# A change to a kernel

A Trainium2 kernel in Tile for eight cores. Each change is traced through the code before it is run; then its result is given, and at the end why.

## The inputs

From the reference program:

~~~python
kernel_name = 'mk_sandwich_d1_jaxref_r4_2d3a0d'
~~~

The reference program's inputs, by name, type and shape, before any split over the cores:

~~~text
L0_attn_x: bfloat16 [4, 1024, 512]
L0_attn_Wq: bfloat16 [512, 512]
L0_attn_Wv: bfloat16 [512, 512]
L0_attn_Wo: bfloat16 [512, 512]
L0_attn_Wg: bfloat16 [512, 512]
L0_attn_ln_gamma: bfloat16 [512]
L0_attn_ln_beta: bfloat16 [512]
L0_attn_beta: bfloat16 [16]
L0_ffn_gate_w: bfloat16 [512, 1536]
L0_ffn_up_w: bfloat16 [512, 1536]
L0_ffn_down_w: bfloat16 [1536, 512]
L0_ffn_gate_scale: bfloat16 [1536]
L0_ffn_up_scale: bfloat16 [1536]
L0_ffn_down_scale: bfloat16 [512]
~~~

## The kernel

This version passes the check below.

~~~python
import numpy as np
from concourse import mybir
from concourse.libnrt import (
    PhysicalAddress,
    get_dma_mask_from_physical,
    logical_to_physical_core_id,
)
P = 128
D = 512
H = 16
T = 512
NT = 4
HT = 256
EPS = 1e-5
BF = mybir.dt.bfloat16
F32 = mybir.dt.float32
I32 = mybir.dt.int32
ALU = mybir.AluOpType
ACTF = mybir.ActivationFunctionType
AX = mybir.AxisListType
GROUPS = [list(range(8))]
WN = ("Wv", "Wq", "Wg", "Wo")
def input_shard_spec():
    ab = ("core_a", "core_b")
    spec = {
        "L0_attn_x": (ab, "hbm", None),
        "L0_ffn_gate_w": (ab, "hbm"),
        "L0_ffn_up_w": (ab, "hbm"),
        "L0_ffn_down_w": (ab, "hbm"),
        "L0_ffn_down_scale": ("hbm",),
    }
    for n in WN:
        spec[f"L0_attn_{n}"] = (ab, "hbm")
    spec["L0_attn_Wo"] = (("core_a", "core_b", "hbm"), None)
    return spec
def _target(arm, rank):
    lg = arm.logical
    phys = logical_to_physical_core_id(lg - lg % 8 + rank, arm.node_id_4, trn_type="TRN2")
    pa = PhysicalAddress.from_phys(phys, node_id=arm.node_id_4)
    return pa, get_dma_mask_from_physical(arm.pa.phys, phys)
def kernel(tc, ins, outs):
    nc = tc.nc
    V, S, G, TE = nc.vector, nc.scalar, nc.gpsimd, nc.tensor
    ET = mybir.EngineType
    x = ins["L0_attn_x"]
    out = outs[0][:, :, :].flatten_outer_dims()
    cst = np.zeros((P, 2 * P + 21), np.float32)
    cst[:, 0:P] = np.eye(P)
    cst[:, P : 2 * P] = np.eye(P)[::-1]
    for q in range(4):
        cst[q * 32 : (q + 1) * 32, 2 * P + q] = 1.0
    cst[0:64, 2 * P + 4] = np.repeat([384.0, 256.0, 128.0, 0.0], 16)
    cst[0:64, 2 * P + 5 :] = np.tile(np.eye(H), (4, 1))
    cst_d = nc.inline_tensor(cst.astype(mybir.dt.np(BF)), name="cst")
    with (
        tc.sbuf_pool(name="sb", bufs=1) as sb,
        tc.sbuf_pool(name="wk", bufs=4) as wk,
        tc.psum_pool(name="pt", bufs=2) as pt,
        tc.psum_pool(name="pv", bufs=4) as pv,
        tc.psum_pool(name="pm", bufs=2) as pm,
    ):
        with tc.manual_schedule(engines={ET.Pool, ET.DVE, ET.PE, ET.Activation, ET.SP}):
            wTs = [sb.tile([P, 8, HT], BF, name=f"wT{k}") for k in range(5)]
            s0r = sb.tile([P, 4], F32, name="s0r")
            wf = [sb.tile([P, 8, 768], BF, name=f"wf{k}") for k in range(3)]
            recv = [sb.tile([P, 8, D], BF, name=f"recv{j}") for j in range(NT)]
            G.memset(s0r[:], 0.0)
            own = [sb.tile([P, 2, D], BF, name=f"own{h}") for h in range(2)]
            wn = [sb.tile([P, HT], BF, name=f"wn{k}") for k in range(3)]
            wno = sb.tile([64, D], BF, name="wno")
            ids = sb.tile([P, 2 * P + 21], BF, name="ids")
            ident, rev = ids[:, 0:P], ids[:, P : 2 * P]
            sel64 = ids[0:64, 2 * P + 5 :]
            qsel, e64 = ids[:, 2 * P : 2 * P + 4], ids[0:64, 2 * P + 4 : 2 * P + 5]
            be64 = sb.tile([64, 1], F32, name="be64")
            be16 = sb.tile([P, H], BF, name="be16")
            beta = ins["L0_attn_beta"]
            wsh = sb.tile([P, 3, 768], BF, name="wsh")
            ds_bc = sb.tile([P, HT], BF, name="ds_bc")
            rows = sb.tile([32, P], BF, name="rows")
            def load_own(h):
                nc.sync.dma_start(
                    out=own[h][:],
                    in_=x[0, h * HT : (h + 1) * HT, :].rearrange("(j p) d -> p j d", p=P),
                )
            load_own(0)
            S.dma_start(out=ids[:], in_=cst_d[:, :])
            nc.sync.dma_start(out=wn[0][:], in_=ins["L0_attn_Wv"][:, :])
            nc.sync.dma_start(out=be16[:], in_=beta[:].partition_broadcast(P))
            load_own(1)
            for k in (1, 2):
                nc.sync.dma_start(out=wn[k][:], in_=ins[f"L0_attn_{WN[k]}"][:, :])
            nc.sync.dma_start(out=wno[:], in_=ins["L0_attn_Wo"][:, :])
            for k, n in enumerate(("gate", "up")):
                nc.sync.dma_start(out=wsh[:, k, :], in_=ins[f"L0_ffn_{n}_w"][:, :])
            nc.sync.dma_start(
                out=wsh[:, 2, :].rearrange("p (s f) -> p s f", s=3),
                in_=ins["L0_ffn_down_w"][:, :].rearrange("(s p) f -> p s f", p=P),
            )
            nc.sync.dma_start(out=ds_bc[:], in_=ins["L0_ffn_down_scale"][:].partition_broadcast(P))
            half = sb.tile([P, 4], F32, name="half")
            V.memset(half[:], 0.5)
            mhalf = sb.tile([P, 2], F32, name="mhalf")
            V.memset(mhalf[:], -0.5)
            epsn = sb.tile([P, 1], F32, name="epsn")
            V.memset(epsn[:], -EPS)
            avg = sb.tile([P, 2], BF, name="avg")
            V.memset(avg[:, 0:1], -1.0 / D)
            V.memset(avg[:, 1:2], 1.0 / D)
            nmean = sb.tile([P, P], BF, name="nmean")
            V.memset(nmean[:], -1.0 / D)
            warm = sb.tile([P, D], BF, name="warm")
            V.memset(warm[:], 0.0)
            tab = sb.tile([P, 1], F32, name="tab")
            S.activation(tab[:], half[:, 0:1], ACTF.Silu)
            for k, n in ((24, "attn_ln_gamma"), (28, "attn_ln_beta"), (0, "ffn_gate_scale"), (12, "ffn_up_scale")):
                r = ins[f"L0_{n}"][:].rearrange("(j p) -> j p", p=P)
                S.dma_start(out=rows[k : k + r.shape[0], :], in_=r)
            pw = pm.tile([P, D], F32, name="mm")
            for _ in range(4):
                TE.matmul(pw[:], warm[:, 0:P], warm[:], start=True, stop=True)
            xn = [sb.tile([P, 2, D], BF, name=f"xn{h}") for h in range(2)]
            xnT = [sb.tile([P, 4, HT], BF, name=f"xnT{h}") for h in range(2)]
            ret = [sb.tile([P, 4, HT], F32, name=f"ret{h}") for h in range(2)]
            p_t = [sb.tile([P, 4, HT], BF, name=f"p{h}") for h in range(2)]
            p2 = [sb.tile([P, 4, HT], BF, name=f"pp{h}") for h in range(2)]
            g_t = [sb.tile([P, 4, HT], BF, name=f"g{h}") for h in range(2)]
            o_t = [sb.tile([P, 4, HT], BF, name=f"o{h}") for h in range(2)]
            zb = [[sb.tile([P, D], BF, name=f"zb{h}{j}") for j in range(2)] for h in range(2)]
            tmp = [sb.tile([P, 2, D], BF, name=f"tmp{h}") for h in range(2)]
            x2 = [sb.tile([P, 2, D], BF, name=f"x2{h}") for h in range(2)]
            x2n = [sb.tile([P, 2, D], BF, name=f"x2n{h}") for h in range(2)]
            x2T = [sb.tile([P, 4, HT], BF, name=f"x2T{h}") for h in range(2)]
            fu = [sb.tile([P, 12, HT], BF, name=f"fu{h}") for h in range(2)]
            stage = [sb.tile([P, D], BF, name=f"stage{j}") for j in range(NT)]
            wt1 = [sb.tile([P, HT], BF, name=f"wt1{k}") for k in range(5)]
            vec = sb.tile([P, 32], F32, name="vec")
            def small(w, name, dt=F32):
                return wk.tile([P, w], dt, name=name)
            def power(n, src, sign):
                y = wk.tile([P, 2], F32, name="ry")
                e = half if sign > 0 else mhalf
                G.tensor_tensor(y[:, 0:n], src, e[:, 0:n], ALU.pow)
                return y
            def wtile(k, d, m):
                return wTs[k][:, 2 * m + d // 2, (d % 2) * P : (d % 2 + 1) * P]
            def wo(k, m):
                return wTs[k][:, :, m * 64 : (m + 1) * 64]
            with tc.collective(
                replica_groups=GROUPS,
                shared_outs=[w[:] for w in (*wTs, s0r, *wf, *recv)],
                sems=5 + 1 + 3 + NT,
            ) as cc:
                sem_w, sem_s, sem_f, sem_o = cc.sems[0:5], cc.sems[5], cc.sems[6:9], cc.sems[9:]
                def gather(dst, src, sem):
                    inc = cc.remote_dma_broadcast_einops(
                        dst, src, remote_sem=sem, repeat="R p f -> S p R f"
                    )
                    cc.wait_inc(sem, inc, acquire=[dst])
                def w_transpose(k):
                    ps = pt.tile([P, 2, P], BF, name="tp")
                    for d in range(2):
                        TE.transpose(ps[:, d, :], wn[k][:, d * P : (d + 1) * P], ident)
                    if k == 0:
                        V.tensor_copy(wt1[k][:], ps[:].rearrange("p a b -> p (a b)"))
                    else:
                        S.activation(wt1[k][:], ps[:].rearrange("p a b -> p (a b)"), ACTF.Copy)
                def wo_transpose():
                    ps = pt.tile([P, 4, 64], BF, name="tp")
                    for m in range(4):
                        TE.transpose(ps[:, m, :], wno[:, m * P : (m + 1) * P], ident[0:64, 0:64])
                    for k, c in ((3, 24), (4, 28)):
                        V.tensor_tensor(
                            wt1[k][:].rearrange("p (m o) -> p m o", m=4), ps[:],
                            vec[:, c : c + 4].unsqueeze(2).to_broadcast([P, 4, 64]), ALU.mult,
                        )
                def w_gather(k):
                    gather(wTs[k][:], wt1[k][:], sem_w[k])
                def bn(src):
                    st = small(6, "st")
                    V.bn_stats(out=st[:], in_=src)
                    return st
                def clip(dst, src):
                    V.tensor_scalar(dst, src, -1.0, 1.0, ALU.mult, ALU.add)
                    V.tensor_scalar(
                        dst, dst, float(np.finfo(np.float32).tiny),
                        float(np.float32(1.0 - 1e-9)), ALU.max, ALU.min,
                    )
                def transp(ps, src, j):
                    for d in range(4):
                        TE.transpose(ps[:, d, j, :], src[:, j, d * P : (d + 1) * P], ident)
                pr64 = sb.tile([64, 1], F32, name="pr64")
                lam64 = sb.tile([64, 1], F32, name="lam64")
                L64 = sb.tile([64, 1], F32, name="L64")
                lam = sb.tile([P, 4], F32, name="lam")
                powT = sb.tile([64, P], BF, name="powT")
                mv = [wk.tile([P, 2, 2], F32, name="mv") for _ in range(2)]
                va = [small(2, "va") for _ in range(2)]
                def norm(dst, src, mean, r):
                    V.tensor_scalar(dst, src, mean, r, ALU.subtract, ALU.mult)
                def aggr(h, sts):
                    for j in range(2):
                        V.bn_aggr(out=mv[h][:, j, :], in_=sts[j][:])
                    V.tensor_scalar(va[h][:], mv[h][:, :, 1], EPS, None, ALU.add)
                    return power(2, va[h][:], -1)
                def norm_x(h, rs):
                    for j in range(2):
                        norm(xn[h][:, j, :], own[h][:, j, :], mv[h][:, j, 0:1], rs[:, j : j + 1])
                def x_transpose(h):
                    for a in range(2):
                        ps = (pt if h else pv).tile([P, 2, 2, P], BF, name="tp" if h else "vq")
                        for j in range(2):
                            for d in range(2):
                                TE.transpose(
                                    ps[:, d, j, :], xn[h][:, j, (2 * a + d) * P : (2 * a + d + 1) * P], ident
                                )
                        S.activation(
                            xnT[h][:, 2 * a : 2 * a + 2, :], ps[:].rearrange("p d j t -> p d (j t)"), ACTF.Copy
                        )
                bs64 = sb.tile([64, H], F32, name="bs64")
                sts = [[bn(own[0][:, 0, :])], []]
                V.tensor_tensor(bs64[:], be16[0:64, :], sel64, ALU.mult)
                V.tensor_reduce(out=be64[:], in_=bs64[:], op=ALU.add, axis=AX.X)
                G.tensor_tensor(pr64[:], half[0:64, 0:1], be64[:], ALU.pow)
                for k in range(3):
                    w_transpose(k)
                w_gather(0)
                pw = pm.tile([P, D], F32, name="mm")
                for _ in range(4):
                    TE.matmul(pw[:], warm[:, 0:P], warm[:], start=True, stop=True)
                sts[0].append(bn(own[0][:, 1, :]))
                rs0 = aggr(0, sts[0])
                clip(lam64[:], pr64[:])
                G.tensor_tensor(L64[:], lam64[:], e64, ALU.pow)
                S.activation(powT[:, 0:1], L64[:], ACTF.Copy)
                w_gather(1)
                w_gather(2)
                for j in range(2):
                    sts[1].append(bn(own[1][:, j, :]))
                rs1 = aggr(1, sts[1])
                bsel = sb.tile([P, 4, 4], F32, name="bsel")
                bet = sb.tile([P, 4], F32, name="bet")
                V.tensor_tensor(
                    bsel[:], be16[:].rearrange("p (m q) -> p m q", q=4),
                    qsel.unsqueeze(1).to_broadcast([P, 4, 4]), ALU.mult,
                )
                V.tensor_reduce(out=bet[:], in_=bsel[:], op=ALU.add, axis=AX.X)
                G.tensor_tensor(lam[:], half[:], bet[:], ALU.pow)
                lb = lam64[:].to_broadcast([64, P - 1])
                V.tensor_tensor_scan(powT[:, 1:P], lb, lb, L64[:], ALU.mult, ALU.bypass)
                psv = pt.tile([P, 32], BF, name="tp")
                TE.transpose(psv[:], rows[:], ident[0:32, 0:32])
                V.tensor_copy(vec[:], psv[:])
                norm_x(0, rs0)
                psw = pt.tile([P, 64], BF, name="tp")
                TE.transpose(psw[:], powT[:], ident[0:64, 0:64])
                wde = sb.tile([P, 64], BF, name="wde")
                V.tensor_copy(wde[:], psw[:])
                psr_ = pt.tile([P, 64], F32, name="tp")
                TE.matmul(psr_[:], rev, wde[:], start=True, stop=True)
                norm_x(1, rs1)
                x_transpose(0)
                wo_transpose()
                wdec = sb.tile([P, NT, H], BF, name="wdec")
                V.tensor_copy(wdec[:].rearrange("p j h -> p (j h)"), psr_[:])
                psA = pv.tile([P, 4, H], F32, name="vq")
                for d in range(4):
                    for j in range(NT):
                        TE.matmul(
                            psA[:, d, :], xn[j // 2][:, j % 2, d * P : (d + 1) * P], wdec[:, j, :],
                            start=(j == 0), stop=(j == NT - 1),
                        )
                Asb = sb.tile([P, 4, H], BF, name="Asb")
                V.tensor_copy(Asb[:], psA[:])
                psS = pv.tile([P, 4, 4], F32, name="vq")
                for m in range(4):
                    for d in range(4):
                        TE.matmul(
                            psS[:, m, :], wtile(0, d, m), Asb[:, d, 4 * m : 4 * m + 4],
                            start=(d == 0), stop=(d == 3),
                        )
                ssel = sb.tile([P, 4, 4], F32, name="ssel")
                s0w = sb.tile([P, 4], F32, name="s0w")
                V.tensor_tensor(
                    ssel[:], psS[:], qsel.unsqueeze(1).to_broadcast([P, 4, 4]), ALU.mult
                )
                V.tensor_reduce(out=s0w[:], in_=ssel[:], op=ALU.add, axis=AX.X)
                for arm in tc.SwitchCoreId([ET.Pool], n=256):
                    r = arm.logical % 8
                    if r % 2 == 0:
                        pa, mask = _target(arm, r + 1)
                        cc.remote_dma(
                            s0r[:], s0w[:], remote_sem=sem_s,
                            pid=pa.pnc, routing_id=pa.rid, dma_engine_mask=mask & -mask,
                        )
                    else:
                        cc.wait_inc(sem_s, 1, acquire=[s0r[:]])
                w_gather(3)
                w_gather(4)
                clip(lam[:], lam[:])
                qA = sb.tile([P, 3, 768], BF, name="qA")
                qW = [sb.tile([P, 768], BF, name=f"qW{k}") for k in range(3)]
                U16 = mybir.dt.uint16
                def quant(k):
                    a, w = qA[:, k, :], wsh[:, k, :]
                    V.tensor_scalar(a.bitcast(U16), w.bitcast(U16), 0x7F80, None, ALU.bitwise_and)
                    V.tensor_scalar(a, a, 2.0**-6, 24.0, ALU.max, ALU.mult)
                    V.tensor_tensor(w, w, a, ALU.add)
                    V.tensor_tensor(qW[k][:], w, a, ALU.subtract)
                    if k == 2:
                        q3 = qW[k][:].rearrange("p (s f) -> p s f", s=3)
                        V.tensor_tensor(q3, q3, ds_bc[:].unsqueeze(1).to_broadcast([P, 3, HT]), ALU.mult)
                    gather(wf[k][:], qW[k][:], sem_f[k])
                def proj(ps, k, h, m):
                    for d in range(4):
                        TE.matmul(ps, wtile(k, d, m), xnT[h][:, d, :], start=(d == 0), stop=(d == 3))
                pvq = [[None] * 4 for _ in range(2)]
                def vq(h, m):
                    pvq[h][m] = pv.tile([P, 2, HT], F32, name="vq")
                    proj(pvq[h][m][:, 0, :], 0, h, m)
                    proj(pvq[h][m][:, 1, :], 1, h, m)
                def scan(h, m):
                    V.tensor_tensor_scan(
                        ret[h][:, m, :], lam[:, m : m + 1].to_broadcast([P, HT]), pvq[h][m][:, 0, :],
                        ret[0][:, m, HT - 1 : HT] if h else s0r[:, m : m + 1], ALU.mult, ALU.add,
                    )
                def pmul(h, m):
                    V.tensor_tensor(p_t[h][:, m, :], ret[h][:, m, :], pvq[h][m][:, 1, :], ALU.mult)
                def psq(h, mm):
                    S.activation(
                        p2[h][:, 2 * mm : 2 * mm + 2, :], p_t[h][:, 2 * mm : 2 * mm + 2, :], ACTF.Square
                    )
                def gproj(h, mm):
                    pg = pm.tile([P, 2, HT], F32, name="mm")
                    for q in range(2):
                        proj(pg[:, q, :], 2, h, 2 * mm + q)
                    S.activation(g_t[h][:, 2 * mm : 2 * mm + 2, :], pg[:], ACTF.Silu)
                def pstats(h):
                    pst = pt.tile([P, 2, 2], F32, name="tp")
                    for k, src in ((0, p_t[h]), (1, p2[h])):
                        for j in range(2):
                            for m in range(4):
                                TE.matmul(
                                    pst[:, j, k : k + 1], src[:, m, j * P : (j + 1) * P], avg[:, k : k + 1],
                                    start=(m == 0), stop=(m == 3),
                                )
                    return pst
                def psmall(pst):
                    nmu, mu2, sv = small(2, "nmu"), small(2, "mu2"), small(2, "sv")
                    V.tensor_copy(nmu[:], pst[:, :, 0])
                    for j in range(2):
                        c = slice(j, j + 1)
                        V.scalar_tensor_tensor(mu2[:, c], nmu[:, c], nmu[:, c], epsn[:], ALU.mult, ALU.add)
                    for j in range(2):
                        c = slice(j, j + 1)
                        V.tensor_scalar(sv[:, c], pst[:, j, 1:2], mu2[:, c], EPS, ALU.subtract, ALU.max)
                    return sv, power(2, sv[:], 1)
                def outproj(k, src, j, dst, last=True):
                    for m in range(4):
                        TE.matmul(
                            dst.rearrange("p (r o) -> p r o", r=8), src[:, m, j * P : (j + 1) * P], wo(k, m),
                            start=(m == 0), stop=(last and m == 3),
                        )
                def zbeta(h, j):
                    pz = pm.tile([P, D], F32, name="mm")
                    outproj(4, g_t[h], j, pz[:])
                    S.activation(zb[h][j][:], pz[:], ACTF.Copy)
                def means(h):
                    pc = pt.tile([P, HT], F32, name="tp")
                    for m in range(4):
                        TE.matmul(pc[:], nmean[:], p_t[h][:, m, :], start=(m == 0), stop=(m == 3))
                    return pc
                def center(h, mm, pc):
                    c = wk.tile([P, 2, HT], BF, name="c1")
                    b = slice(2 * mm, 2 * mm + 2)
                    V.tensor_tensor(c[:], p_t[h][:, b, :], pc[:].unsqueeze(1).to_broadcast([P, 2, HT]), ALU.add)
                    V.tensor_tensor(o_t[h][:, b, :], c[:], g_t[h][:, b, :], ALU.mult)
                def zproj(h, j):
                    pz = pm.tile([P, D], F32, name="mm")
                    outproj(3, o_t[h], j, pz[:], last=False)
                    return pz
                def zdiag(h, j, pz, dev):
                    dg = wk.tile([P, P], BF, name="dg")
                    V.tensor_scalar(dg[:], ident, dev[:, j : j + 1], None, ALU.mult)
                    TE.matmul(pz[:], dg[:], zb[h][j][:], start=False, stop=True)
                class Z:
                    def __init__(self, h, j, pz, sv):
                        self.h, self.j, self.pz, self.sv = h, j, pz, sv
                    def stats(self):
                        self.st = bn(self.pz[:])
                    def r1(self):
                        self.mv = small(2, "zmv")
                        V.bn_aggr(out=self.mv[:], in_=self.st[:])
                        vz = small(1, "vz")
                        V.scalar_tensor_tensor(
                            vz[:], self.sv[:, self.j : self.j + 1], EPS, self.mv[:, 1:2], ALU.mult, ALU.add
                        )
                        self.rz = power(1, vz[:], -1)
                    def add(self):
                        h, j = self.h, self.j
                        sm, sq = small(1, "sm"), small(1, "sq")
                        V.scalar_tensor_tensor(
                            tmp[h][:, j, :], self.pz[:], self.rz[:, 0:1], own[h][:, j, :],
                            ALU.mult, ALU.add, accum_out=sm[:],
                        )
                        jk = wk.tile([P, D], BF, name="jk")
                        S.activation(jk[:], tmp[h][:, j, :], ACTF.Square, scale=D**-0.5, accum_out=sq[:])
                        self.sm, self.sq = sm, sq
                    def mean2(self):
                        self.m = small(1, "zm")
                        m2 = small(1, "zm2")
                        V.tensor_scalar(self.m[:], self.sm[:], 1.0 / D, None, ALU.mult)
                        V.scalar_tensor_tensor(
                            m2[:], self.m[:], self.m[:, 0:1], epsn[:], ALU.mult, ALU.add
                        )
                        self.m2 = m2
                    def r2(self):
                        self.v2 = small(1, "v2")
                        V.tensor_scalar(self.v2[:], self.sq[:], self.m2[:], EPS, ALU.subtract, ALU.max)
                        self.rx = power(1, self.v2[:], -1)
                    def norm(self):
                        h, j = self.h, self.j
                        norm(x2n[h][:, j, :], tmp[h][:, j, :], self.m[:, 0:1], self.rx[:, 0:1])
                    def resid(self):
                        h, j = self.h, self.j
                        nmc = small(1, "nmc")
                        V.scalar_tensor_tensor(
                            nmc[:], self.mv[:, 0:1], -1.0, self.rz[:, 0:1], ALU.mult, ALU.mult
                        )
                        S.activation(x2[h][:, j, :], tmp[h][:, j, :], ACTF.Identity, bias=nmc[:, 0:1])
                def ffn(h, i):
                    pgu = pv.tile([P, 2, HT], F32, name="vq")
                    for k in range(2):
                        for d in range(4):
                            TE.matmul(
                                pgu[:, k, :],
                                wf[k][:, 2 * d + i // 6, (i % 6) * P : (i % 6 + 1) * P],
                                x2T[h][:, d, :], start=(d == 0), stop=(d == 3),
                            )
                    gt = wk.tile([P, HT], BF, name="gt")
                    S.activation(gt[:], pgu[:, 0, :], ACTF.Silu, scale=vec[:, i : i + 1])
                    V.scalar_tensor_tensor(
                        fu[h][:, i, :], pgu[:, 1, :], vec[:, 12 + i : 13 + i], gt[:], ALU.mult, ALU.mult
                    )
                def down(h, j):
                    py = (pm if h else pt).tile([P, D], F32, name="mm" if h else "tp")
                    for i in range(12):
                        q, s = i // 3, i % 3
                        TE.matmul(
                            py[:].rearrange("p (h f) -> p h f", h=2),
                            fu[h][:, i, j * P : (j + 1) * P],
                            wf[2][:, 2 * q : 2 * q + 2, s * HT : (s + 1) * HT],
                            start=(i == 0), stop=(i == 11),
                        )
                    return py
                class Y:
                    def __init__(self, h, j):
                        self.h, self.j = h, j
                        self.py = down(h, j)
                    def stats(self):
                        self.st = bn(self.py[:])
                    def r(self):
                        self.mv = small(2, "ymv")
                        V.bn_aggr(out=self.mv[:], in_=self.st[:])
                        v = small(1, "yv")
                        V.tensor_scalar(v[:], self.mv[:, 1:2], EPS, None, ALU.add)
                        self.ry = power(1, v[:], -1)
                    def fin(self):
                        h, j = self.h, self.j
                        jj = 2 * h + j
                        yn = wk.tile([P, D], BF, name="yn")
                        norm(yn[:], self.py[:], self.mv[:, 0:1], self.ry[:, 0:1])
                        V.tensor_tensor(stage[jj][:], yn[:], x2[h][:, j, :], ALU.add)
                        self.send()
                    def fin_split(self):
                        h, j = self.h, self.j
                        jj = 2 * h + j
                        yn = wk.tile([P, D], BF, name="yn")
                        nb = small(1, "nb")
                        V.scalar_tensor_tensor(
                            nb[:], self.mv[:, 0:1], -1.0, self.ry[:, 0:1], ALU.mult, ALU.mult
                        )
                        norm(yn[:, 0:HT], self.py[:, 0:HT], self.mv[:, 0:1], self.ry[:, 0:1])
                        S.activation(
                            yn[:, HT:D], self.py[:, HT:D], ACTF.Identity, bias=nb[:, 0:1], scale=self.ry[:, 0:1]
                        )
                        V.tensor_tensor(stage[jj][:, 0:HT], yn[:, 0:HT], x2[h][:, j, 0:HT], ALU.add)
                        V.tensor_tensor(stage[jj][:, HT:D], yn[:, HT:D], x2[h][:, j, HT:D], ALU.add)
                        self.send()
                    def send(self):
                        jj = 2 * self.h + self.j
                        for arm in tc.SwitchCoreId([ET.Pool], n=256):
                            r = arm.logical % 8
                            pa, mask = _target(arm, 0)
                            cc.remote_dma(
                                recv[jj][:, r, :], stage[jj][:], remote_sem=sem_o[jj],
                                pid=pa.pnc, routing_id=pa.rid, dma_engine_mask=mask,
                            )
                            if r == 0:
                                cc.wait_inc(sem_o[jj], 4 * 16 + 4 * 8, acquire=[recv[jj][:]])
                psx = [None, None]
                def x2_transpose(h, j):
                    psx = (pm if h else pt).tile([P, 4, P], BF, name="mm" if h else "tp")
                    for d in range(4):
                        TE.transpose(psx[:, d, :], x2n[h][:, j, d * P : (d + 1) * P], ident)
                    if j == 0:
                        S.activation(x2T[h][:, :, 0:P], psx[:], ACTF.Copy)
                    else:
                        V.tensor_copy(x2T[h][:, :, P:HT], psx[:])
                quant(0)
                for m in range(4):
                    vq(0, m)
                for mm in range(2):
                    gproj(0, mm)
                quant(1)
                x_transpose(1)
                zbeta(0, 0)
                for m in range(4):
                    scan(0, m)
                    pmul(0, m)
                    if m % 2:
                        psq(0, m // 2)
                pc = means(0)
                pst = pstats(0)
                zbeta(0, 1)
                center(0, 0, pc)
                sv, dev = psmall(pst)
                center(0, 1, pc)
                pz = [zproj(0, j) for j in range(2)]
                for j in range(2):
                    zdiag(0, j, pz[j], dev)
                z = [Z(0, j, pz[j], sv) for j in range(2)]
                for f in z:
                    f.stats()
                    f.r1()
                vq(1, 0)
                vq(1, 1)
                for f in z:
                    f.add()
                for mm in range(2):
                    gproj(1, mm)
                for f in z:
                    f.mean2()
                    f.r2()
                for j in range(2):
                    z[j].norm()
                    x2_transpose(0, j)
                scan(1, 0)
                pmul(1, 0)
                ffn(0, 0)
                z[0].resid()
                scan(1, 1)
                ffn(0, 1)
                z[1].resid()
                pmul(1, 1)
                psq(1, 0)
                vq(1, 2)
                ffn(0, 2)
                scan(1, 2)
                pmul(1, 2)
                vq(1, 3)
                ffn(0, 3)
                scan(1, 3)
                zbeta(1, 0)
                ffn(0, 4)
                pmul(1, 3)
                psq(1, 1)
                zbeta(1, 1)
                ffn(0, 5)
                quant(2)
                pc = means(1)
                ffn(0, 6)
                pst = pstats(1)
                center(1, 0, pc)
                ffn(0, 7)
                sv, dev = psmall(pst)
                center(1, 1, pc)
                ffn(0, 8)
                pz = [zproj(1, 0)]
                zdiag(1, 0, pz[0], dev)
                z = [Z(1, 0, pz[0], sv)]
                ffn(0, 9)
                z[0].stats()
                pz.append(zproj(1, 1))
                zdiag(1, 1, pz[1], dev)
                z.append(Z(1, 1, pz[1], sv))
                ffn(0, 10)
                z[0].r1()
                z[1].stats()
                z[1].r1()
                ffn(0, 11)
                for f in z:
                    f.add()
                for f in z:
                    f.mean2()
                    f.r2()
                y0 = Y(0, 0)
                y1 = Y(0, 1)
                for j in range(2):
                    z[j].norm()
                    x2_transpose(1, j)
                for f in z:
                    f.resid()
                y0.stats()
                y0.r()
                y0.fin()
                for i in range(12):
                    ffn(1, i)
                    if i == 1:
                        y1.stats()
                    if i == 2:
                        y1.r()
                    if i == 3:
                        y1.fin()
                y0 = Y(1, 0)
                y0.stats()
                y0.r()
                y0.fin()
                y1 = Y(1, 1)
                y1.stats()
                y1.r()
                y1.fin_split()
        ov = out.rearrange("(r j p) d -> j p r d", r=8, p=P)
        for arm in tc.SwitchCoreId([mybir.EngineType.SP], n=256):
            if arm.logical % 8 == 0:
                for j in range(NT):
                    nc.sync.dma_start(out=ov[j], in_=recv[j][:])
~~~

## The check

Each version is built for the chip and then run in the instruction-level simulator with its race detector on. The run must end, and the outputs must be finite and agree with the reference within bounds. A version can fail by a data race, a semaphore race, a deadlock, NaN or inf, wrong values, a read of memory that it has not written, or a refusal by the build. The simulator fills memory that was never written with NaN and refuses most reads of bytes that still belong to an earlier tile. Tile gives a tile its slot at its first write; tiles of one tag take their slots in the order in which the code first writes them, while other ready work may be reordered; a deadlock over slots is found when the kernel is built.

## Change 1, to the kernel above

~~~diff
--- before.py
+++ after.py
@@ -84,9 +84,9 @@
                     in_=x[0, h * HT : (h + 1) * HT, :].rearrange("(j p) d -> p j d", p=P),
                 )
             load_own(0)
+            S.dma_start(out=be16[:], in_=beta[:].partition_broadcast(P))
             S.dma_start(out=ids[:], in_=cst_d[:, :])
             nc.sync.dma_start(out=wn[0][:], in_=ins["L0_attn_Wv"][:, :])
-            nc.sync.dma_start(out=be16[:], in_=beta[:].partition_broadcast(P))
             load_own(1)
             for k in (1, 2):
                 nc.sync.dma_start(out=wn[k][:], in_=ins[f"L0_attn_{WN[k]}"][:, :])
@@ -218,25 +218,32 @@
                             xnT[h][:, 2 * a : 2 * a + 2, :], ps[:].rearrange("p d j t -> p d (j t)"), ACTF.Copy
                         )
                 bs64 = sb.tile([64, H], F32, name="bs64")
-                sts = [[bn(own[0][:, 0, :])], []]
+                def heat(n):
+                    pw = pm.tile([P, D], F32, name="mm")
+                    for _ in range(n):
+                        TE.matmul(pw[:], warm[:, 0:P], warm[:], start=True, stop=True)
                 V.tensor_tensor(bs64[:], be16[0:64, :], sel64, ALU.mult)
                 V.tensor_reduce(out=be64[:], in_=bs64[:], op=ALU.add, axis=AX.X)
                 G.tensor_tensor(pr64[:], half[0:64, 0:1], be64[:], ALU.pow)
+                sts = [[bn(own[0][:, 0, :])], []]
                 for k in range(3):
                     w_transpose(k)
                 w_gather(0)
-                pw = pm.tile([P, D], F32, name="mm")
-                for _ in range(4):
-                    TE.matmul(pw[:], warm[:, 0:P], warm[:], start=True, stop=True)
-                sts[0].append(bn(own[0][:, 1, :]))
-                rs0 = aggr(0, sts[0])
                 clip(lam64[:], pr64[:])
                 G.tensor_tensor(L64[:], lam64[:], e64, ALU.pow)
                 S.activation(powT[:, 0:1], L64[:], ACTF.Copy)
+                sts[0].append(bn(own[0][:, 1, :]))
+                rs0 = aggr(0, sts[0])
+                sts[1].append(bn(own[1][:, 0, :]))
+                lb = lam64[:].to_broadcast([64, P - 1])
+                V.tensor_tensor_scan(powT[:, 1:P], lb, lb, L64[:], ALU.mult, ALU.bypass)
+                psw = pt.tile([P, 64], BF, name="tp")
+                TE.transpose(psw[:], powT[:], ident[0:64, 0:64])
                 w_gather(1)
                 w_gather(2)
-                for j in range(2):
-                    sts[1].append(bn(own[1][:, j, :]))
+                sts[1].append(bn(own[1][:, 1, :]))
+                wde = sb.tile([P, 64], BF, name="wde")
+                V.tensor_copy(wde[:], psw[:])
                 rs1 = aggr(1, sts[1])
                 bsel = sb.tile([P, 4, 4], F32, name="bsel")
                 bet = sb.tile([P, 4], F32, name="bet")
@@ -246,23 +253,18 @@
                 )
                 V.tensor_reduce(out=bet[:], in_=bsel[:], op=ALU.add, axis=AX.X)
                 G.tensor_tensor(lam[:], half[:], bet[:], ALU.pow)
-                lb = lam64[:].to_broadcast([64, P - 1])
-                V.tensor_tensor_scan(powT[:, 1:P], lb, lb, L64[:], ALU.mult, ALU.bypass)
+                heat(2)
+                psr_ = pt.tile([P, 64], F32, name="tp")
+                TE.matmul(psr_[:], rev, wde[:], start=True, stop=True)
                 psv = pt.tile([P, 32], BF, name="tp")
                 TE.transpose(psv[:], rows[:], ident[0:32, 0:32])
-                V.tensor_copy(vec[:], psv[:])
-                norm_x(0, rs0)
-                psw = pt.tile([P, 64], BF, name="tp")
-                TE.transpose(psw[:], powT[:], ident[0:64, 0:64])
-                wde = sb.tile([P, 64], BF, name="wde")
-                V.tensor_copy(wde[:], psw[:])
-                psr_ = pt.tile([P, 64], F32, name="tp")
-                TE.matmul(psr_[:], rev, wde[:], start=True, stop=True)
-                norm_x(1, rs1)
-                x_transpose(0)
-                wo_transpose()
+                heat(4)
                 wdec = sb.tile([P, NT, H], BF, name="wdec")
                 V.tensor_copy(wdec[:].rearrange("p j h -> p (j h)"), psr_[:])
+                norm_x(0, rs0)
+                norm_x(1, rs1)
+                V.tensor_copy(vec[:], psv[:])
+                x_transpose(0)
                 psA = pv.tile([P, 4, H], F32, name="vq")
                 for d in range(4):
                     for j in range(NT):
@@ -285,6 +287,7 @@
                     ssel[:], psS[:], qsel.unsqueeze(1).to_broadcast([P, 4, 4]), ALU.mult
                 )
                 V.tensor_reduce(out=s0w[:], in_=ssel[:], op=ALU.add, axis=AX.X)
+                wo_transpose()
                 for arm in tc.SwitchCoreId([ET.Pool], n=256):
                     r = arm.logical % 8
                     if r % 2 == 0:
@@ -301,16 +304,21 @@
                 qA = sb.tile([P, 3, 768], BF, name="qA")
                 qW = [sb.tile([P, 768], BF, name=f"qW{k}") for k in range(3)]
                 U16 = mybir.dt.uint16
-                def quant(k):
+                def quant(k, e):
                     a, w = qA[:, k, :], wsh[:, k, :]
                     V.tensor_scalar(a.bitcast(U16), w.bitcast(U16), 0x7F80, None, ALU.bitwise_and)
-                    V.tensor_scalar(a, a, 2.0**-6, 24.0, ALU.max, ALU.mult)
-                    V.tensor_tensor(w, w, a, ALU.add)
-                    V.tensor_tensor(qW[k][:], w, a, ALU.subtract)
+                    yield
+                    e.tensor_scalar(a, a, 2.0**-6, 24.0, ALU.max, ALU.mult)
+                    yield
+                    e.tensor_tensor(w, w, a, ALU.add)
+                    yield
+                    e.tensor_tensor(qW[k][:], w, a, ALU.subtract)
                     if k == 2:
+                        yield
                         q3 = qW[k][:].rearrange("p (s f) -> p s f", s=3)
-                        V.tensor_tensor(q3, q3, ds_bc[:].unsqueeze(1).to_broadcast([P, 3, HT]), ALU.mult)
+                        e.tensor_tensor(q3, q3, ds_bc[:].unsqueeze(1).to_broadcast([P, 3, HT]), ALU.mult)
                     gather(wf[k][:], qW[k][:], sem_f[k])
+                    yield
                 def proj(ps, k, h, m):
                     for d in range(4):
                         TE.matmul(ps, wtile(k, d, m), xnT[h][:, d, :], start=(d == 0), stop=(d == 3))
@@ -507,22 +515,28 @@
                         S.activation(x2T[h][:, :, 0:P], psx[:], ACTF.Copy)
                     else:
                         V.tensor_copy(x2T[h][:, :, P:HT], psx[:])
-                quant(0)
+                q1 = quant(1, G)
+                next(q1)
+                next(q1)
+                for _ in quant(0, V):
+                    pass
+                for _ in q1:
+                    pass
                 for m in range(4):
                     vq(0, m)
                 for mm in range(2):
                     gproj(0, mm)
-                quant(1)
-                x_transpose(1)
-                zbeta(0, 0)
                 for m in range(4):
                     scan(0, m)
                     pmul(0, m)
                     if m % 2:
                         psq(0, m // 2)
+                    if m == 1:
+                        zbeta(0, 0)
                 pc = means(0)
                 pst = pstats(0)
                 zbeta(0, 1)
+                x_transpose(1)
                 center(0, 0, pc)
                 sv, dev = psmall(pst)
                 center(0, 1, pc)
@@ -547,6 +561,8 @@
                     x2_transpose(0, j)
                 scan(1, 0)
                 pmul(1, 0)
+                for _ in quant(2, G):
+                    pass
                 ffn(0, 0)
                 z[0].resid()
                 scan(1, 1)
@@ -567,7 +583,6 @@
                 psq(1, 1)
                 zbeta(1, 1)
                 ffn(0, 5)
-                quant(2)
                 pc = means(1)
                 ffn(0, 6)
                 pst = pstats(1)
~~~

### Trace

1. Hunks in order.
 - `be16` DMA: moved from the sync queue to the ACT queue, ahead of `ids`.
 - Prologue: adds `heat(n)` (pool `pm`, tag `mm`). Reorders `bn`/`aggr` (tags `st`, `va`, `ry`), the lam64/L64 chain, the `powT` scan, `psw` (tag `tp`) and `wde`.
 - Next: `heat(2)`, `psr_`, `psv` (both `tp`), `heat(4)`, then the `wdec` copy, `norm_x`, the `vec` copy, `x_transpose(0)` (tag `vq`).
 - `wo_transpose` (`tp`, `wt1[3]`, `wt1[4]`) moves after `s0w`.
 - `quant` becomes a generator with an engine argument; it touches `qA`, `wsh`, `qW`, `ds_bc`, `wf`, `sem_f`.
 - Main sequence: quant 1 runs on Pool, interleaved with quant 0 on DVE. `zbeta(0, 0)` goes into the scan loop, and `x_transpose(1)` goes after `zbeta(0, 1)`.
 - `quant(2, G)` moves ahead of `ffn(0, 0)`.

2. `be16`. It has the same destination, source and size, with a different HWDGE issuer. The Trainium skill's DMA page makes plain copies from SP and ACT equivalent, ordered only by completion semaphores. The first reader is `V.tensor_tensor(bs64[:], be16[0:64, :], sel64, ALU.mult)`, and Tile adds its wait for both DMAs. Closed.

3. Names and first writes in the prologue. `bs64` is defined before its use. `be64` is written before the Pool `pow`, `pr64` before `clip(lam64...)`, and `lam64` before `L64`. Both are written before the scan `V.tensor_tensor_scan(powT[:, 1:P], lb, lb, L64[:], ...)`. Column 0 comes from `S.activation(powT[:, 0:1], ...)`. The transpose into `psw` is issued after both writers, so all 128 columns are written. `wde` precedes `psr_`, `psr_` precedes `wdec`, and `psv` precedes `vec`. `vec` is copied before `wo_transpose` reads columns 24 to 31. `rows` gets 4+4+12+12 = 32 rows. Nothing is read unwritten.

4. Can the new Pool order hang? Pool runs `pr64`, gather 0 and its wait, `L64`, `rs0`, gathers 1 and 2, `rs1`, `lam`.
 - Gather 0 needs `wt1[0]`, which DVE copies before `clip(lam64...)`, so DVE needs nothing from Pool beyond `pr64`, and that is not used until the clip.
 - `L64` needs the clip, which precedes `aggr(0)` on DVE.
 - The scan needs `L64`, which precedes `rs0` on Pool.
 - Gathers 1 and 2 need ACT copies that do not depend on the scan.
 - The `wde` copy needs PE's `psw`, which needs the scan and column 0. Both come earlier.
 Every core reaches each gather without needing a peer's later work. No cycle.

5. Tag `st` (4 slots): three `bn` tiles and then the fourth, with `aggr(0)` releasing two between. Tag `ry` holds `rs0` and `rs1` until `norm_x`. Both fit.

6. `heat`. In tag `mm`, the initial `pw` is tile 1, `heat(2)` is tile 2 and `heat(4)` is tile 3. Each matmul has `start=True, stop=True`, and nobody reads the result. Tile 3 waits only for tile 1's own matmuls on the same PE. `warm` was memset. `gproj(0,0)` is tile 4 and `gproj(0,1)` tile 5, after heats that end by themselves. Closed.

7. Tag `tp`, two slots, first part: w0, w1, w2, then `psw` = 4, `psr_` = 5, `psv` = 6, `wo_transpose` = 7.
 - Tile 4 needs an ACT or DVE copy of an earlier w tile; these come earlier on their engines.
 - Tile 5 needs w2's slot (ACT copy).
 - Tile 6 needs `psw` freed by the `wde` copy.
 - Tile 7 needs the `wdec` copy, which is on DVE ahead of `norm_x`.
 The wait of DVE for `psr_` depends on `wde` only. `psr_` and `psv` sit in different tiles and hence different banks, so the transpose clears no bits of the matmul. Closed by `V.tensor_copy(wdec[:]...)`.

8. Tag `vq`, four slots: `x_transpose(0)` takes 1 and 2, `psA` 3, `psS` 4, and `vq(0,0..3)` 5 to 8. The freeing reads are the ACT copies, `Asb` and `ssel`. None depends on later PE work.

9. `wo_transpose` after `s0w`: DVE's two multiplies still precede the Pool's `w_gather(3)` and `w_gather(4)`. The `sem_s` exchange of even and odd cores stands between and depends on `s0w` only. Odd cores wait for an even core that needs nothing from them there. Closed.

10. Generator by hand. The first `next(q1)` does DVE `bitwise_and` for k=1. The second does Pool `max, mult` and stops. `quant(0, V)` runs the and, the scale, the add, the subtract and gather `wf[0]`, then the trailing yield. The rest of `q1` runs Pool add, Pool subtract and gather `wf[1]`. For k=2 the extra yield precedes the `ds_bc` multiply, and that precedes the gather. No statement is skipped. Each `sem_f[k]` gets one gather and one wait, as before.

11. Are the Pool operands legal? All are SBUF bf16 at partition 0: `qA`, `wsh`, `qW`, `ds_bc`. None is PSUM. The bitwise op stays on DVE. The Trainium skill's GPSIMD page warns that a Pool instruction must not read partitions another core wrote in the preceding one without a wait. Here each element is read in the partition that wrote it, so core k reads its own 16 partitions.
 Values: a = 1.5·2^(e+4), so w+a in bf16 rounds at step 2^(e-3), and the subtraction is exact. The page says the ordinary elementwise path computes in fp32. It does not state the rounding of the bf16 store, so a small doubt remains there.

12. `quant(2, G)` earlier: Pool has done half 0's `r2` powers. The gather of `wf[2]` needs `wsh` and `ds_bc` only, loaded at the start. Later Pool powers for half 1 wait behind it, but no core's contribution to this gather needs those. The first reader of `wf[2]` is `down`, later. Closed.

13. `zbeta(0, 0)` at m=1. Its `mm` tile is 6 and needs tile 4, freed by the ACT Silu. It reads all of `g_t[0]`, whose two Silus precede it on ACT. ACT then holds psq(0,0), the zbeta copy and psq(0,1), none needing later PE work. Closed.

14. `x_transpose(1)` in `tp`. `pc` = 8, `pst` = 9, and the two transposes = 10 and 11. Tile 10 needs the slot of `pst`, whose last reader is in `psmall(pst)`, written after the transpose, and tile 11 that of `pc`, whose last reader is `center(0, 1, pc)`. Is that a cycle? PE stops at tile 10.
 - DVE continues: `center(0,0)` needs `pc`, `p_t` and `g_t`, all produced earlier.
 - `psmall` needs `pst`, complete before.
 - `center(0,1)` needs the same inputs as the first center.
 The Pool power for `dev` is needed only by `zdiag`, on DVE after the centers. None of these needs PE at or after tile 10, nor ACT behind the transposes' copies. So DVE frees 8 and 9, and PE goes on.
 Tile assigns slots at first write while other ready work goes ahead, so the build has an order: the DVE readers of `pst` and `pc`, then the transposes that take their slots. The cost is a PE stall. `xnT[1]` is still written before `vq(1, 0)`.

15. Forecast. No unwritten read, illegal operand or changed semaphore count was found. The riskiest new accesses are tiles 10 and 11 in step 14, closed by `psmall(pst)` and `center(0, 1, pc)` reading only finished PE work. The remaining risks are a builder that would insist on program order for those slots, and Pool rounding. A pass is expected.

Verdict before the run: it passes the check (chance of passing: 73 in 100).

### Result

The version passed the check.

## Why change 1 passed

A near version was refused by the build:

~~~text
AssertionError: tensor_scalar on nc.gpsimd: op0=bitwise_and and op1=bypass must each be one of bypass, add, subtract, mult, max, min, is_equal, is_gt, is_ge, is_le, is_lt, the Pool engine's TENSOR_SCALAR op set (neuron-cc: NCC_IXCG966 "Instruction engine check failed (Pool)"; a bit-vector op pair is a Vector-engine-only form there, NCC_IBIR766). not_equal and the bit-vector ops run on nc.vector.tensor_scalar; divide, pow, mod and abs_max on neither engine's tensor_scalar
~~~

From that version to this one:

~~~diff
--- before.py
+++ after.py
@@ -307,5 +307,5 @@
                 def quant(k, e):
                     a, w = qA[:, k, :], wsh[:, k, :]
-                    e.tensor_scalar(a.bitcast(U16), w.bitcast(U16), 0x7F80, None, ALU.bitwise_and)
+                    V.tensor_scalar(a.bitcast(U16), w.bitcast(U16), 0x7F80, None, ALU.bitwise_and)
                     yield
                     e.tensor_scalar(a, a, 2.0**-6, 24.0, ALU.max, ALU.mult)
~~~

Two places could most easily have broken.

The first is the engine of each quantisation step. The near version's message states the rule: `tensor_scalar` on `nc.gpsimd` accepts only a short list of ops, and `bitwise_and` runs on `nc.vector`. With `quant(1, G)` and `quant(2, G)`, the near version's `e.tensor_scalar(a.bitcast(U16), ...)` reached Pool, and the build refused it. This version prints `V.tensor_scalar(a.bitcast(U16), w.bitcast(U16), 0x7F80, None, ALU.bitwise_and)`, and hands Pool only `max`, `mult`, `add` and `subtract` on SBUF tiles. In the generator the gather follows the last arithmetic write of `qW[k]`, and `for _ in q1` runs it to the end.

The second is `x_transpose(1)`, now in tag `tp` after `pc` and `pst` have taken both slots. Its first tile needs the slot of `pst`, last read in `psmall(pst)`, which stands later in the code; its second needs that of `pc`, last read by `center(0, 1, pc)`, which stands later still. Those DVE readers need only `p_t`, `g_t`, `pc` and `pst`, all produced earlier, and `dev` is first needed in `zdiag`. So DVE frees both slots and PE goes on. This order follows from the code; no printed run isolates it.

The trace in hindsight. The forecast was right; step 11 ("The bitwise op stays on DVE") and step 14 decided it.

Step 4, "gather 0 and its wait", is false: `cc.wait_inc` here, without block_collective, runs nothing on Pool; later accesses of the acquired buffer wait. Step 9, "Odd cores wait for an even core", holds, but not on Pool at the `cc.wait_inc`: it is the scans reading `s0r` that wait.

Step 5, "three `bn` tiles and then the fourth, with `aggr(0)` releasing two between", is false: `aggr(0)` follows the second. Step 13, "It reads all of `g_t[0]`", is false: `zbeta(0, 0)` reads 128 of 256 columns in each of four blocks.

The pass settles the slot doubt and, within the check's bounds, Pool rounding in the simulator; the chip's rounding is not run.

To carry over. When elementwise work moves from the Vector engine to Pool through an engine argument, check each op against Pool's list for that instruction; one bit-vector step among legal arithmetic is enough for a refusal.
